# A change to a kernel

A Trainium2 kernel in Tile. Each change is traced through the code before it is run; then its result is given, and at the end why.

## The inputs

The reference program's inputs, by name, type and shape:

~~~text
L0_attn_x: float32 [4, 2048, 512]
L0_attn_mu_r: float32 [512]
L0_attn_mu_k: float32 [512]
L0_attn_mu_v: float32 [512]
L0_attn_wkv_w: float32 [512]
L0_attn_wkv_u: float32 [512]
L0_attn_Wr: float32 [512, 512]
L0_attn_Wk: float32 [512, 512]
L0_attn_Wv: float32 [512, 512]
L0_attn_Wo: float32 [512, 512]
L0_ffn_W1: float32 [2048, 512]
L0_ffn_W2: float32 [512, 2048]
L0_ffn_W3: float32 [2048, 512]
~~~

## The kernel

This version passes the check below.

~~~python
from contextlib import ExitStack
import concourse.bass as bass
import concourse.tile as tile
from concourse import mybir
from concourse.bass import ds, ts
from concourse._compat import with_exitstack
F32 = mybir.dt.float32
AF = mybir.ActivationFunctionType
ALU = mybir.AluOpType
PSUM = bass.MemoryType.PSUM
DRAM = bass.MemoryType.DRAM
P = 128
H = 512
TB = 2 * H
TP = TB // P
OFF = 4
EPS = 1e-5
PP0 = -1e38
class InOrder:
    def __init__(self, tc, engine):
        self.tc, self.engine = tc, engine
    def __getattr__(self, op):
        issue = getattr(self.engine, op)
        def ordered(*args, **kwargs):
            return self.tc.keep_in_program_order(issue(*args, **kwargs))
        return ordered
@with_exitstack
def tile_rwkv_attn_hadamard_ffn(
    ctx: ExitStack,
    tc: tile.TileContext,
    x: bass.AP,
    xT: bass.AP,
    vecs: bass.AP,
    wrkv: bass.AP,
    wpart: bass.AP,
    w2: bass.AP,
    wo: bass.AP,
    had: bass.AP,
    eye: bass.AP,
    outT: bass.AP,
    n_batch: int,
):
    nc = tc.nc
    NT, C = x.shape
    F = 2 * w2.shape[1] * P
    NB = C // P
    KH = NB // 2
    NF = F // P
    NR = (NF + NB) // 2
    QR = NR // 2
    n_blocks = NT // TB
    per_batch = n_blocks // n_batch
    pe, dve, act, pool, sp = (InOrder(tc, e) for e in (nc.tensor, nc.vector, nc.scalar, nc.gpsimd, nc.sync))
    const = ctx.enter_context(tc.tile_pool(name="const", bufs=1))
    ring_a = ctx.enter_context(tc.tile_pool(name="ring_a", bufs=3))
    small = ctx.enter_context(tc.tile_pool(name="small", bufs=2))
    ps = ctx.enter_context(tc.tile_pool(name="ps", bufs=1, space=PSUM))
    dram = ctx.enter_context(tc.tile_pool(name="dram", bufs=1, space=DRAM))
    part_w = dram.tile([3 * KH + NF, P, 7, KH, P], F32, name="part_w")
    down_w = dram.tile([2, 7, KH, P, QR, P], F32, name="down_w")
    deep_w = dram.tile([5, 7, P, QR, P], F32, name="deep_w")
    stat_d = dram.tile([n_blocks, 2, TB], F32, name="stat_d")
    right = const.tile([P, 2, NR, TB], F32, name="right")
    xnT = const.tile([P, NB, OFF + TB], F32, name="xnT")
    tf = const.tile([P, 4, KH, H], F32, name="tf")
    k_sb, v_sb = (const.tile([P, NB, TB], F32, name=n) for n in ("k_sb", "v_sb"))
    pieces_w = const.tile([P, 8, QR, P], F32, name="pieces_w")
    sa, sb = (const.tile([P, OFF + TB], F32, name=n) for n in ("sa", "sb"))
    e1b, e1 = (const.tile([P, TB], F32, name=n) for n in ("e1b", "e1"))
    banks = [ps.tile([P, H], F32, name=f"bank{b}") for b in range(8)]
    turn = [0]
    NP = NF // 2
    def unit(j):
        return right[:, j // NP, j % NP, :]
    def r_of(h):
        return right[:, h // KH, NP + h % KH, :]
    def row_of(kind, h):
        return r_of(h) if kind == 0 else (k_sb, v_sb)[kind - 1][:, h, :]
    def half_ring(n, *shape):
        flat = pieces_w[:, 4 * (n % 2) : 4 * (n % 2) + 4].rearrange("p u q c -> p (u q c)")
        size = 1
        for d in shape:
            size *= d
        names = [f"d{a}" for a in range(len(shape))]
        return flat[:, 0:size].rearrange(f"p ({' '.join(names)}) -> p {' '.join(names)}", **dict(zip(names, shape)))
    def bank():
        turn[0] += 1
        return banks[(turn[0] - 1) % 8]
    x_tok = k_sb.rearrange("p b t -> p (b t)").rearrange("p (t c) -> p t c", c=C)
    spread = v_sb[:, 0:2, :]
    stage = [v_sb[:, 2 + s // 2, ts(s % 2, H)] for s in range(4)]
    u2_of = [e1b[:, ts(g, H)] for g in range(KH)]
    x22_of = [e1[:, ts(g, H)] for g in range(KH)]
    mix_of = {1: tf.rearrange("p f k t -> p (f k t)").rearrange("p (b t) -> p b t", t=TB)}
    mix_of[2], mix_of[0] = right[:, 0, 0:NB, :], right[:, 0, NB : 2 * NB, :]
    t4_of = {kind: unit(NP + n) for n, kind in enumerate((1, 2, 0))}
    vec = const.tile([P, 5, NB], F32, name="vec")
    omm = const.tile([P, 3, NB], F32, name="omm")
    weff = const.tile([P, NB], F32, name="weff")
    had_sb, eye_sb, ones = (const.tile([P, P], F32, name=n) for n in ("had_sb", "eye_sb", "ones"))
    neg_half = const.tile([P, TP], F32, name="neg_half")
    carry = const.tile([P, NB, 3], F32, name="carry")
    def load_tokens(i):
        sp.dma_start(out=x_tok, in_=x[ds(i * TB, TB), :].rearrange("(p t) c -> p t c", p=P))
    def load_channels(i, t0=0, n=TB):
        dst = xnT[:, :, OFF + t0 : OFF + t0 + n]
        sp.dma_start(out=dst, in_=xT[:, ds(i * TB + t0, n)].rearrange("(b p) t -> p b t", p=P))
    def token_statistics(key, tok):
        m = tok.shape[1]
        st = small.tile([P, TP, nc.vector.BN_STATS_DIM], F32, tag="st", name=f"st_{key}")
        mv = small.tile([P, TP, nc.vector.BN_AGGR_DIM], F32, tag="mv", name=f"mv_{key}")
        rs = small.tile([P, 2, TP], F32, tag="rs", name=f"rs_{key}")
        for t in range(m):
            dve.bn_stats(out=st[:, t, :], in_=tok[:, t, :])
        for t in range(m):
            dve.bn_aggr(out=mv[:, t, :], in_=st[:, t, :])
        dve.tensor_scalar(rs[:, 0, 0:m], mv[:, 0:m, 1], EPS, None, ALU.add)
        pool.tensor_tensor(rs[:, 0, 0:m], rs[:, 0, 0:m], neg_half[:, 0:m], ALU.pow)
        dve.scalar_tensor_tensor(rs[:, 1, 0:m], mv[:, 0:m, 0], -1.0, rs[:, 0, 0:m], ALU.mult, ALU.mult)
        return rs
    def statistics(i):
        rs = token_statistics(i, x_tok)
        sp.dma_start(out=stat_d[i].rearrange("s (p t) -> p s t", p=P), in_=rs)
        sp.dma_start(out=spread, in_=stat_d[i].unsqueeze(0).to_broadcast([P, 2, TB]))
    def token_before(i):
        if i % per_batch == 0:
            dve.memset(xnT[:, :, OFF - 1 : OFF], 0.0)
        else:
            dve.tensor_copy(xnT[:, :, OFF - 1 : OFF], xnT[:, :, OFF + TB - 1 : OFF + TB])
    def normalize():
        for b in range(NB):
            for s, op in ((0, ALU.mult), (1, ALU.add)):
                xb = xnT[:, b, OFF : OFF + TB]
                dve.tensor_tensor(xb, xb, spread[:, s, :], op)
                yield
    HT = H // P
    def load_first_tokens(t, m):
        src = x[ds(t * P, m * P), :].rearrange("(t p) c -> p t c", p=P)
        sp.dma_start(out=x_tok[:, t : t + m, :], in_=src)
    def first_statistics(half):
        return token_statistics(f"f{half}", x_tok[:, half * HT : (half + 1) * HT, :])
    def first_diagonals(half, rs):
        diag = v_sb[:, half, :].rearrange("p (s t q) -> p s t q", s=2, q=P)
        for t in range(HT):
            dve.tensor_scalar(diag[:, 0, t], eye_sb, rs[:, 0, t : t + 1], None, ALU.mult)
            act.activation(diag[:, 1, t], eye_sb, AF.Copy, scale=rs[:, 1, t : t + 1])
        return diag
    def first_spread(diag):
        pts = []
        for s in range(2):
            pts.append(bank())
            pe.matmul(pts[s], lhsT=ones, rhs=diag[:, s].rearrange("p t q -> p (t q)"), start=True, stop=True)
        return pts
    def first_normalized(half, pts):
        for b in range(NB + 1):
            if b < NB:
                xb = xnT[:, b, OFF + half * H : OFF + (half + 1) * H]
                dve.tensor_tensor(xb, xb, pts[0], ALU.mult)
                dve.tensor_tensor(xb, xb, pts[1], ALU.add)
                mix_before(1, b, half * H, H)
            if b:
                mix_here(1, b - 1, half * H, H)
    def mix_before(kind, b, t0=0, n=TB):
        m, before = mix_of[kind][:, b, t0 : t0 + n], xnT[:, b, OFF - 1 + t0 : OFF - 1 + t0 + n]
        act.activation(m, before, AF.Copy, scale=omm[:, kind, b : b + 1])
    def mix_here(kind, b, t0=0, n=TB):
        m, here = mix_of[kind][:, b, t0 : t0 + n], xnT[:, b, OFF + t0 : OFF + t0 + n]
        dve.scalar_tensor_tensor(m, here, vec[:, kind, b : b + 1], m, ALU.mult, ALU.add)
    def mixed_block(kind, b):
        mix_before(kind, b)
        mix_here(kind, b)
    def mixed(kind):
        for b in range(NB):
            mixed_block(kind, b)
    def load_square(i, kind):
        t = half_ring({1: 0, 2: 1, 0: 0}[kind], NB, C)
        sp.dma_start(out=t, in_=wrkv[kind])
        return t
    def projected(kind, w, h, half):
        pt = bank()
        for b in range(NB):
            pe.matmul(
                pt, lhsT=w[:, b, ts(h, P)], rhs=mix_of[kind][:, b, ts(half, H)], start=(b == 0), stop=(b == NB - 1)
            )
        dst = row_of(kind, h)[:, ts(half, H)]
        if kind == 0:
            act.activation(dst, pt, AF.Tanh, scale=0.5)
        else:
            act.copy(dst, pt)
    def wkv(h):
        w_h, u_h = weff[:, h : h + 1], vec[:, 4, h : h + 1]
        r, k, v = (row_of(kind, h) for kind in range(3))
        a0, a1, b0, b1 = sa[:, OFF - 1 : OFF - 1 + TB], sa[:, OFF : OFF + TB], sb[:, OFF - 1 : OFF - 1 + TB], sb[:, OFF : OFF + TB]
        first_a, first_b, last_a, last_b = a0[:, 0:1], b0[:, 0:1], a1[:, TB - 1 : TB], b1[:, TB - 1 : TB]
        tt, stt, scan, copy = dve.tensor_tensor, dve.scalar_tensor_tensor, dve.tensor_tensor_scan, dve.tensor_copy
        cy = [carry[:, h, n : n + 1] for n in range(3)]
        def exp(t):
            act.activation(t, t, AF.Exp)
        copy(first_a, cy[0])
        scan(a1, w_h.to_broadcast([P, TB]), k, first_a, ALU.add, ALU.max)
        tt(b1, k, a1, ALU.subtract)
        yield
        stt(e1b, a0, w_h, a1, ALU.add, ALU.subtract)
        stt(e1, k, u_h, a0, ALU.add, ALU.max)
        stt(k, k, u_h, e1, ALU.add, ALU.subtract)
        tt(e1, a0, e1, ALU.subtract)
        copy(cy[0], last_a)
        yield
        exp(b1)
        exp(e1b)
        yield
        copy(first_a, cy[1])
        tt(a1, b1, v, ALU.mult)
        scan(a1, e1b, a1, first_a, ALU.mult, ALU.add)
        copy(cy[1], last_a)
        yield
        exp(k)
        exp(e1)
        yield
        copy(first_b, cy[2])
        scan(b1, e1b, b1, first_b, ALU.mult, ALU.add)
        copy(cy[2], last_b)
        tt(v, k, v, ALU.mult)
        yield
        num, den = e1, e1b
        tt(den, e1, b0, ALU.mult)
        tt(den, den, k, ALU.add)
        dve.reciprocal(den[:, 0:H], den[:, 0:H])
        yield
        dve.reciprocal(den[:, H:TB], den[:, H:TB])
        yield
        tt(num, e1, a0, ALU.mult)
        tt(num, num, v, ALU.add)
        stt(r, r, 1.0, num, ALU.add, ALU.mult)
        stt(r, r, 0.5, den, ALU.mult, ALU.mult)
        yield
    def quarters(m, first):
        return [m[:, kh * KH : (kh + 1) * KH, first + t * H : first + (t + 1) * H] for kh in range(2) for t in range(2)]
    def by_tile(t):
        return t.rearrange("p (k t) -> p k t", t=H)
    b11, b12, b21, b22 = quarters(xnT, OFF)
    t1, t2, t3, t4 = (tf[:, n] for n in range(4))
    def token_forms():
        sub = ALU.subtract
        pool.tensor_tensor(t1, b12, b11, sub)
        pool.tensor_tensor(t2, b22, t1, sub)
        pool.tensor_tensor(t3, b22, b12, sub)
        pool.tensor_tensor(t4, b21, t2, sub)
    def mix_forms(kind):
        m11, m12, m21, m22 = quarters(mix_of[kind], 0)
        if kind == 1:
            f1, f2 = (by_tile(s[:, OFF : OFF + TB]) for s in (sa, sb))
        else:
            slot = half_ring({2: 1, 0: 0}[kind], 2, KH, H)
            f1, f2 = slot[:, 0], slot[:, 1]
        f4 = by_tile(t4_of[kind])
        right_of[kind] = (m11, m21, m22, f1, f2, m12, f4)
        for out, x, y in ((f1, m12, m11), (f2, m22, f1), (m12, m22, m12), (f4, m21, f2)):
            dve.tensor_tensor(out, x, y, ALU.subtract)
            yield
    right_of = {"up": (b11, b21, b22, t1, t2, t3, t4)}
    def seven(key, w, right, tail, on11, on22, on12):
        m11, m21, m22, f1, f2, f3, f4 = right
        def product(pt, form, right, start):
            for b in range(KH):
                pe.matmul(
                    pt, lhsT=w[:, form, b, :], rhs=right[:, b, :], start=start and b == 0, stop=b == KH - 1,
                    skip_group_check=True,
                )
        s5 = small.tile([P, H], F32, tag="s5", name=f"s5_{key}")
        pa, pf, pb, pc, pd = (bank() for _ in range(5))
        product(pa, 0, m11, True)
        act.copy(pb, pa)
        product(pf, 4, f1, True)
        act.copy(s5, pf)
        product(pb, 5, f2, False)
        act.copy(pc, pb)
        for f in tail:
            f()
        product(pa, 1, m21, False)
        on11(pa)
        product(pb, 3, f3, False)
        act.copy(pd, pb)
        on22(pa, pb, s5)
        product(pc, 6, m22, False)
        on12(pc, s5)
        product(pd, 2, f4, False)
        return pb, pc, pd
    def seven_forms(t, a11, a12, a22, a21):
        sub = ALU.subtract
        pool.tensor_tensor(t[1], a21, a22, ALU.add)
        pool.tensor_tensor(t[2], t[1], a11, sub)
        pool.tensor_tensor(t[3], a12, t[2], sub)
        pool.tensor_tensor(t[0], a11, a21, sub)
    def forms_in(t):
        seven_forms([t[:, n] for n in range(3, 7)], *(t[:, n] for n in range(4)))
    def load_parts(i, n):
        t = ring_a.tile([P, 7, KH, P], F32, tag="a", name=f"part_{i}_{n}")
        if is_first(i, n):
            sp.dma_start(out=t[:, 0:4], in_=wpart[n])
            forms_in(t)
        else:
            sp.dma_start(out=t, in_=part_w[n])
        return t
    def is_first(i, n):
        return i == (1 if n < 3 * KH else 0)
    def keep_parts(i, n, t):
        if is_first(i, n):
            sp.dma_start(out=part_w[n], in_=t)
    def projected_pair(i, n, w, tail, hook):
        keep_parts(i, n, w)
        kind, g = (1, 2, 0)[n // KH], n % KH
        d11, d12, d21, d22 = (row_of(kind, mh * KH + g)[:, ts(t, H)] for mh in range(2) for t in range(2))
        def out(d, p):
            if kind == 0:
                act.activation(d, p, AF.Tanh, scale=0.5)
            else:
                act.copy(d, p)
        def on11(pa):
            out(d11, pa)
            hook()
        def on22(pa, pb, s5):
            dve.tensor_tensor(d22, pb, s5, ALU.add)
            hook()
        def on12(pc, s5):
            dve.tensor_tensor(d12, pc, s5, ALU.add)
            hook()
        pb, pc, pd = seven(f"{i}_r{n}", w, right_of[kind], tail, on11, on22, on12)
        left = [lambda: out(d21, pd)]
        if kind == 0:
            left += [lambda: out(d22, d22), lambda: out(d12, d12)]
        return left
    def up(i, j, w, tail, step):
        keep_parts(i, 3 * KH + j, w)
        h0, h1 = unit(j)[:, 0:H], unit(j)[:, H:TB]
        def on11(pa):
            act.activation(h0, pa, AF.Tanh, scale=0.5)
        def on22(pa, pb, s5):
            dve.scalar_tensor_tensor(h0, h0, 1.0, pa, ALU.add, ALU.mult)
            step()
            dve.tensor_tensor(pb, pb, s5, ALU.add)
        def on12(pc, s5):
            dve.tensor_tensor(pc, pc, s5, ALU.add)
            step()
        pb, pc, pd = seven(f"{i}_{j}", w, right_of["up"], tail, on11, on22, on12)
        return (
            lambda: act.activation(h1, pc, AF.Tanh, scale=0.5),
            lambda: dve.tensor_tensor(h0, h0, pd, ALU.mult),
            lambda: dve.scalar_tensor_tensor(h1, h1, 1.0, pc, ALU.add, ALU.mult),
            lambda: dve.tensor_tensor(h1, h1, pb, ALU.mult),
        )
    fold = [unit(NP + n) for n in range(NP)]
    def fold_load(n, m):
        for a in range(n, m):
            sp.dma_start(out=fold[a].rearrange("p (k c) -> p k c", c=C), in_=w2[:, a])
    def fold_products(n, m):
        left = []
        for part in (fold[a][:, ts(k, C)] for a in range(n, m) for k in range(2)):
            pt = bank()
            pe.matmul(pt, lhsT=had_sb, rhs=part, start=True, stop=True)
            left.append((part, pt))
        return left
    def fold_evict(left):
        for part, pt in left:
            act.mul(part, pt, 0.5 / float(F) ** 0.5)
    def fold_butterflies():
        at, spare = list(fold), e1
        s = 1
        while s < NP:
            for a in range(NP):
                if a & s:
                    continue
                xa, xb = at[a], at[a | s]
                dve.tensor_tensor(spare, xa, xb, ALU.subtract)
                dve.tensor_tensor(xa, xa, xb, ALU.add)
                at[a | s], spare = spare, xb
            s *= 2
        for a in range(NP):
            x0, x1 = at[a][:, 0:C], at[a][:, C : 2 * C]
            dve.tensor_tensor(spare[:, 0:C], x0, x1, ALU.add)
            dve.tensor_tensor(spare[:, C : 2 * C], x0, x1, ALU.subtract)
            at[a], spare = spare, at[a]
        return sorted(enumerate(at), key=lambda p: p[1] is not e1)
    def down_parts(n):
        t = half_ring(n, 7, KH, P)
        if n >= NP:
            sp.dma_start(out=t[:, 0:4], in_=wo[n - NP])
        return t
    def down_forms(j, at, t):
        n, a = at[j] if j < NP else (j, None)
        def keep(form, src):
            far = down_w[n // QR, form : form + src.shape[1], :, :, n % QR, :]
            sp.dma_start(out=far.rearrange("f g p c -> p (f g) c"), in_=src.rearrange("p f g c -> p (f g) c"))
        if n < NP:
            a = a.rearrange("p (k m g c) -> p k m g c", k=2, m=2, c=P)
            seven_forms([t[:, f] for f in range(4)], a[:, 0, 0], a[:, 1, 0], a[:, 1, 1], a[:, 0, 1])
            for form, src in ((0, a[:, 0, 0:1]), (1, a[:, 1]), (3, t[:, 0:4])):
                keep(form, src)
        else:
            forms_in(t)
            keep(0, t)
    PARTS = ((0, 0), (1, 0), (1, 1), (0, 1))
    DEEP = (1, 4, 6, 5, 2)
    def deep_forms(m):
        t = pieces_w[:, 0:7]
        for n, (rh, g) in enumerate(PARTS):
            sp.dma_start(out=t[:, n], in_=down_w[rh, DEEP[m], g])
        forms_in(t)
        return t
    def keep_deep(m, t):
        sp.dma_start(out=deep_w[m].rearrange("f p q c -> p f q c"), in_=t)
    def plain(form):
        return [("plain", form, PARTS[n]) for n in (0, 1, 3, 2)]
    def deep(m, *which):
        return [("deep", m, n) for n in which]
    order = (0, 1, 4, 6, 5, 3, 2)
    whole_program = [p for form in order for p in plain(form)]
    p1 = plain(0)
    program = [p1[0], p1[1], *deep(0, 0, 1), p1[2], *deep(0, 2), p1[3], *deep(0, 3, 4, 5), *deep(1, 0), *deep(0, 6)]
    for m, n in ((1, 1), (2, 0), (1, 2), (2, 1), (1, 3), (1, 4), (2, 2), (1, 5), (2, 3), (2, 4), (2, 5), (1, 6), (2, 6)):
        program += deep(m, n)
    for m, n in ((3, 0), (3, 1), (4, 0), (3, 2), (4, 1), (3, 3), (3, 4), (4, 2), (3, 5), (4, 3), (4, 4), (3, 6), (4, 5)):
        program += deep(m, n)
    p7 = plain(3)
    program += [p7[0], *deep(4, 6), *p7[1:]]
    DEEP_AT = (0, 4, 5, 6, 1, 3, 2)
    def piece(i, u):
        return pieces_w[:, (u + 4 - len(program if i else whole_program)) % 8]
    def load_piece(i, u):
        pieces = program if i else whole_program
        if u < len(pieces):
            kind, form, n = pieces[u]
            src = down_w[n[0], form, n[1]] if kind == "plain" else deep_w[form, DEEP_AT[n]]
            sp.dma_start(out=piece(i, u), in_=src)
    whole, lo, hi = slice(0, H), slice(0, H // 2), slice(H // 2, H)
    x11, x12, x22 = stage[0:2], stage[2:4], x22_of
    x21 = x11
    def quarter(kh, half, rh, cols):
        return right[:, kh, rh * QR : (rh + 1) * QR, ds(half * H + cols.start, cols.stop - cols.start)]
    def parts_of(kh, half):
        return [quarter(kh, half, rh, cols) for rh in range(2) for cols in (lo, hi)]
    def difference(out, x0, x1):
        dve.tensor_tensor(out, x0, x1, ALU.subtract)
    def differences(out, x0, x1):
        for o, p0, p1 in zip(out, x0, x1):
            difference(o, p0, p1)
    def add(slot, pt, cols=whole):
        dve.tensor_tensor(slot[:, cols], pt[:, cols], slot[:, cols], ALU.add)
    class Down:
        def __init__(self, i):
            self.i, self.u = i, 0
        def at(self, mh, g, half):
            return ts(mh * KH + g, P), ds(self.i * TB + half * H, H)
        def residual(self, slots, mh, half):
            for g in range(KH):
                c, t = self.at(mh, g, half)
                sp.dma_start(out=slots[g], in_=xT[c, t])
        def store(self, slot, mh, g, half, cols=whole):
            c, t = self.at(mh, g, half)
            sp.dma_start(out=outT[c, t][:, cols], in_=slot[:, cols])
        def product(self, what, pt, rows, cols, start=False):
            assert what == (program if self.i else whole_program)[self.u]
            load_piece(self.i, self.u + 7)
            self.u += 1
            self.matmuls(pt, self.u - 1, rows, cols, start)
        def matmuls(self, pt, u, rows, cols, start=False):
            w = piece(self.i, u)
            for n in range(QR):
                pe.matmul(
                    pt[:, cols], lhsT=w[:, n, :], rhs=rows[:, n, :], start=start and n == 0, stop=n == QR - 1,
                    skip_group_check=True,
                )
        def plain_step(self, form, g, rh, pts, y, start=False):
            self.product(("plain", form, (rh, g)), pts[g], quarter(*y, rh, whole), whole, start and rh == 0)
        def plain_product(self, form, pts, y, then, start=False):
            for g in range(KH):
                for rh in range(2):
                    self.plain_step(form, g, rh, pts, y, start)
                then(g)
    def down_whole(i, advance, next_parts):
        d = Down(i)
        y11, y12, y21, y22 = (parts_of(kh, half) for kh in range(2) for half in range(2))
        pa, pb, pc = ([bank() for _ in range(KH)] for _ in range(3))
        s5 = [small.tile([P, H], F32, tag="s5", name=f"s5_{i}_d{g}") for g in range(KH)]
        d.residual(x11, 0, 0)
        d.plain_product(0, pa, (0, 0), lambda g: act.copy(pb[g], pa[g]), True)
        differences(y11, y12, y11)
        advance(1)
        next_parts()
        def c11(g):
            add(x11[g], pa[g])
            d.store(x11[g], 0, g, 0)
        d.plain_product(1, pa, (1, 0), c11)
        d.residual(x12, 0, 1)
        d.residual(x22, 1, 1)
        advance(8)
        d.plain_product(4, pc, (0, 0), lambda g: act.copy(s5[g], pc[g]), True)
        differences(y12, y22, y12)
        for g in range(KH):
            add(x22[g], s5[g])
        advance(4)
        d.plain_product(6, pc, (1, 1), lambda g: None)
        differences(y22, y22, y11)
        d.plain_product(5, pb, (1, 1), lambda g: act.copy(u2_of[g], pb[g]))
        differences(y21, y21, y22)
        for g in range(KH):
            add(x12[g], pc[g])
            add(x12[g], u2_of[g])
            d.store(x12[g], 0, g, 1)
        d.residual(x21, 1, 0)
        advance(3)
        def c22(g):
            add(x22[g], pb[g])
            d.store(x22[g], 1, g, 1)
        d.plain_product(3, pb, (0, 1), c22)
        advance(7)
        def c21(g):
            add(x21[g], pb[g])
            d.store(x21[g], 1, g, 0)
        d.plain_product(2, pb, (1, 0), c21)
    class Deep:
        def __init__(self, down, m, banks_of, rights, slots):
            self.m = m
            self.down, (self.a, self.b, self.f), self.q, self.t = down, banks_of, rights, slots
            self.s5 = small.tile([P, H // 2], F32, tag="s5", name=f"s5_{down.i}_d{m}")
        def clear(self):
            for pt in (self.a, self.f):
                act.activation(pt[:, lo], had_sb.unsqueeze(1).to_broadcast([P, 2, P]), AF.Copy, scale=0.0)
        def forms(self, *which):
            q11, q12, q21, q22 = self.q
            t1, t2, t3, t4 = self.t
            for n in which:
                difference(*((t1, q12, q11), (t2, q22, t1), (t3, q22, q12), (t4, q21, t2))[n])
        def step(self, *which):
            q11, q12, q21, q22 = self.q
            t1, t2, t3, t4 = self.t
            a, b, f = self.a, self.b, self.f
            for n in which:
                pt, rows, cols = (
                    (a, q11, lo), (f, t1, lo), (b, t2, hi), (a, q22, hi), (a, q21, lo), (b, t3, hi), (b, t4, lo),
                )[n]
                self.down.product(("deep", self.m, n), pt, rows, cols)
                if n == 0:
                    act.copy(b[:, hi], a[:, lo])
                elif n == 1:
                    act.copy(self.s5, f[:, lo])
                elif n == 2:
                    act.copy(a[:, hi], b[:, hi])
                elif n == 5:
                    act.copy(b[:, lo], b[:, hi])
        def onto(self, slots, *which):
            for g in which:
                add(slots[g], (self.a, self.b)[g])
                dve.tensor_tensor(slots[g][:, hi], slots[g][:, hi], self.s5, ALU.add)
    def down(i, advance, next_parts, last):
        d = Down(i)
        y11, y12, y21, y22 = (parts_of(kh, half) for kh in range(2) for half in range(2))
        pa = [bank() for _ in range(KH)]
        sets = [[bank() for _ in range(3)] for _ in range(2)]
        free = [s.rearrange("p f k c -> p (f k c)")[:, 0 : QR * (H // 2)].rearrange("p (q t) -> p q t", q=QR) for s in (
            ring_a.tile([P, 7, KH, P], F32, tag="a", name=f"right_{i}_{n}") for n in range(3))]
        k_flat, tf_flat = k_sb.rearrange("p b t -> p (b t)"), tf.rearrange("p f k t -> p (f k t)")
        in_k, in_tf = (
            [flat[:, ds(n * QR * H // 2, QR * H // 2)].rearrange("p (q t) -> p q t", q=QR) for n in range(3)]
            for flat in (k_flat, tf_flat)
        )
        d0 = Deep(d, 0, sets[0], y21, [*free, in_tf[0]])
        d1 = Deep(d, 1, sets[1], y11, [*in_k, in_tf[1]])
        d2 = Deep(d, 2, sets[0], y22, [*free, in_tf[2]])
        d3 = Deep(d, 3, sets[1], y22, [*in_k, y22[2]])
        d4 = Deep(d, 4, sets[0], y21, [*free, y21[2]])
        def forms(out, x0, x1, n):
            difference(out[n], x0[n], x1[n])
        def first(g, rh):
            d.plain_step(0, g, rh, pa, (0, 0), True)
        d.residual(x11, 0, 0)
        d.residual(x12, 0, 1)
        d.residual(x22, 1, 1)
        d0.clear()
        d0.forms(0, 1, 2, 3)
        first(0, 0)
        first(0, 1)
        d1.clear()
        add(x11[0], pa[0])
        advance(1)
        d0.step(0, 1)
        first(1, 0)
        for n in (0, 1):
            forms(y11, y12, y11, n)
        d1.forms(0)
        d0.step(2)
        for n in (0, 1):
            forms(y12, y22, y12, n)
        first(1, 1)
        add(x11[1], pa[1])
        for g in range(KH):
            act.copy(u2_of[g], pa[g])
        for n in (2, 3):
            forms(y11, y12, y11, n)
        d1.forms(1)
        d0.step(3, 4)
        d0.onto(x11, 0)
        d1.forms(2, 3)
        d0.step(5)
        d1.step(0)
        d0.step(6)
        for n in (2, 3):
            forms(y12, y22, y12, n)
        d2.forms(0)
        d0.onto(x11, 1)
        d2.clear()
        d2.forms(1)
        d1.step(1)
        d2.step(0)
        d2.forms(2, 3)
        d1.step(2)
        d2.step(1)
        d1.step(3, 4)
        for n in (0, 1):
            forms(y22, y22, y11, n)
        for g in range(KH):
            d.store(x11[g], 0, g, 0)
        d1.onto(x12, 0)
        d1.onto(x22, 0)
        d2.step(2)
        d3.forms(0)
        d1.step(5)
        advance(2)
        d2.step(3)
        forms(y22, y22, y11, 3)
        d2.step(4)
        forms(y22, y22, y11, 2)
        d2.onto(x12, 0)
        d.residual(x21, 1, 0)
        d2.step(5)
        d3.clear()
        for n in (0, 1):
            forms(y21, y21, y22, n)
        d1.step(6)
        d1.onto(x12, 1)
        d1.onto(x22, 1)
        d2.step(6)
        d2.onto(x12, 1)
        d3.step(0)
        d4.clear()
        d3.step(1)
        d3.forms(1)
        d4.forms(0)
        d4.step(0)
        for n in (3, 2):
            forms(y21, y21, y22, n)
        d3.step(2)
        d4.forms(1)
        d4.step(1)
        d3.forms(2)
        d3.step(3)
        advance(2)
        d3.step(4)
        d3.forms(3)
        d4.step(2)
        d4.forms(2)
        d3.onto(u2_of, 0)
        act.copy(pa[0], u2_of[0])
        d3.step(5)
        def c12(g):
            add(x12[g], u2_of[g])
            d.store(x12[g], 0, g, 1)
        c12(0)
        d4.step(3)
        advance(2)
        d4.step(4)
        d4.forms(3)
        d3.step(6)
        d3.onto(u2_of, 1)
        act.copy(pa[1], u2_of[1])
        c12(1)
        d4.step(5)
        d4.onto(x21, 0)
        d.plain_step(3, 0, 0, pa, (0, 1))
        advance(2)
        d4.step(6)
        d4.onto(x21, 1)
        next_parts()
        advance(7)
        def ends(pt, g, cols=whole):
            for slots, half in ((x22, 1), (x21, 0)):
                add(slots[g], pt, cols)
                d.store(slots[g], 1, g, half, cols)
        d.plain_step(3, 0, 1, pa, (0, 1))
        ends(pa[0], 0)
        if not last:
            for rh in range(2):
                d.plain_step(3, 1, rh, pa, (0, 1))
            ends(pa[1], 1)
            return
        other = sets[0][2]
        act.copy(other[:, hi], pa[1][:, hi])
        for pt, cols in ((pa[1], lo), (other, hi)):
            for rh in range(2):
                d.matmuls(pt, d.u + rh, quarter(0, 1, rh, cols), cols)
            ends(pt, 1, cols)
    pool.memset(neg_half, -0.5)
    pool.memset(ones, 1.0)
    load_first_tokens(0, 2)
    load_first_tokens(2, 2)
    sp.dma_start(out=had_sb, in_=had)
    sp.dma_start(out=eye_sb, in_=eye)
    sp.dma_start(out=vec, in_=vecs.rearrange("p (v c) -> p v c", v=5))
    fold_load(0, 2)
    load_channels(0, 0, H)
    fold_load(2, 4)
    w_next = load_square(0, 1)
    load_first_tokens(HT, HT)
    load_channels(0, H, H)
    fold_load(4, NP)
    act.activation(weff, vec[:, 3, :], AF.Exp)
    diag_0 = first_diagonals(0, first_statistics(0))
    dve.tensor_scalar(omm, vec[:, 0:3, :], -1.0, 1.0, ALU.mult, ALU.add)
    dve.tensor_scalar(weff, weff, -1.0, None, ALU.mult)
    token_before(0)
    left = fold_products(0, 1)
    spread_0 = first_spread(diag_0)
    left += fold_products(1, 3)
    first_normalized(0, spread_0)
    fold_evict(left)
    diag_1 = first_diagonals(1, first_statistics(1))
    pending = {}
    for i in range(n_blocks):
        last = i + 1 == n_blocks
        if i % per_batch == 0:
            dve.memset(carry[:, :, 0:1], PP0)
            dve.memset(carry[:, :, 1:3], 0.0)
        pieces = (None for h in range(NB) for _ in wkv(h))
        def step():
            next(pieces, None)
        tail = ()
        if i == 0:
            for kind, after in ((1, 2), (2, 0), (0, None)):
                w = w_next
                if after is not None:
                    w_next = load_square(i, after)
                    if kind != 1:
                        mixed(after)
                if kind == 2:
                    token_forms()
                for n in range(2 * NB):
                    if kind == 1:
                        if n == NB - 1:
                            spread_1 = first_spread(diag_1)
                        if n == NB:
                            left = fold_products(3, 5)
                            first_normalized(1, spread_1)
                            fold_evict(left)
                            mixed(2)
                        projected(kind, w, n % NB, n // NB)
                    else:
                        projected(kind, w, n // 2, n % 2)
                    if kind == 2 and n == 2:
                        fold_evict(fold_products(5, NP))
                        folded = fold_butterflies()
            parts = [load_parts(i, 3 * KH + n) for n in range(2)]
        else:
            def mix_chores(*kinds):
                for kind in kinds:
                    mix_before(kind, 0)
                    for b in range(NB):
                        if b + 1 < NB:
                            mix_before(kind, b + 1)
                        mix_here(kind, b)
                        yield
                    yield from mix_forms(kind)
            for kind in (1, 2) if i == 1 else (1,):
                next(pending[kind])
            chores, hooks = mix_chores(0) if i == 1 else mix_chores(2, 0), [0]
            for n in range(3 * KH):
                parts.append(load_parts(i, n + 2))
                if n == KH:
                    token_forms()
                def hook():
                    hooks[0] += 1
                    for _ in range(1 if i == 1 or hooks[0] % 3 else 2):
                        next(chores, None)
                    if hooks[0] in (9, 11, 12, 14, 15, 17, 18):
                        step()
                tail = projected_pair(i, n, parts.pop(0), tail, hook)
        for j in range(NF):
            if i == 0 and j < NR:
                t = down_parts(0) if j == 0 else t_next
                t_next = down_parts(j + 1) if j + 1 < NR else None
                down_forms(j, folded, t)
            if j + 2 < NF:
                parts.append(load_parts(i, 3 * KH + j + 2))
            if i == 1 and j in (3, 5, 7, 9, 11):
                keep_deep(j // 2 - 1, t)
            if i == 1 and j in (1, 3, 5, 7, 9):
                t = deep_forms(j // 2)
            if j == NF - 1:
                for u in range(7):
                    load_piece(i, u)
            tail = up(i, j, parts.pop(0), tail, step)
        for f in tail:
            f()
        for _ in pieces:
            pass
        def next_tokens():
            token_before(i + 1)
            load_channels(i + 1)
            statistics(i + 1)
            yield
            yield from normalize()
            for kind in (1, 2) if i == 0 else (1,):
                for b in range(NB):
                    mixed_block(kind, b)
                    yield
                pending[kind] = mix_forms(kind)
                for _ in range(3):
                    next(pending[kind])
                    yield
        chores = iter(()) if last else next_tokens()
        def advance(n):
            for _ in range(n):
                next(chores, None)
        def next_parts():
            if not last:
                parts.extend(load_parts(i + 1, n) for n in range(2))
        if not last:
            load_tokens(i + 1)
        if i == 0:
            down_whole(i, advance, next_parts)
        else:
            down(i, advance, next_parts, last)
def kernel(**inputs):
    import numpy as np
    import concourse.bacc as bacc
    from concourse.bass_utils import run_bass_kernel_spmd
    a = {n.split("_", 1)[1]: np.asarray(v) for n, v in inputs.items()}
    x = a["attn_x"]
    B, T, C = x.shape
    vecs = np.stack([a["attn_" + n] for n in ("mu_r", "mu_k", "mu_v", "wkv_w", "wkv_u")])
    vecs = vecs.reshape(5, C // P, P).transpose(2, 0, 1).reshape(P, 5 * (C // P))
    had = np.ones((1, 1), np.float32)
    while had.shape[0] < P:
        had = np.block([[had, had], [had, -had]])
    F, KH = a["ffn_W1"].shape[0], C // P // 2
    def square(w):
        return w.T.reshape(C // P, P, C).transpose(1, 0, 2)
    def parts(w_t):
        return w_t.reshape(2, KH, P, -1)
    w1, w3 = (parts(a["ffn_" + n].T).reshape(2, KH, P, F // P, P) for n in ("W1", "W3"))
    wup = np.stack([w1[0], w1[1], w3[1], w3[0]]).transpose(3, 2, 0, 1, 4)
    wkvr = [parts(a["attn_" + n].T).reshape(2, KH, P, 2, KH, P) for n in ("Wk", "Wv", "Wr")]
    wkvr = [np.stack([w[0, :, :, 0], w[1, :, :, 0], w[1, :, :, 1], w[0, :, :, 1]]).transpose(3, 2, 0, 1, 4) for w in wkvr]
    w2 = a["ffn_W2"].T.reshape(2, F // P // 2, P, C).transpose(2, 1, 0, 3)
    wo = parts(a["attn_Wo"].T).reshape(2, KH, P, 2, KH, P)
    wo = np.stack([wo[0, :, :, 0], wo[1, :, :, 0], wo[1, :, :, 1], wo[0, :, :, 1]]).transpose(1, 2, 0, 3, 4)
    arrays = {
        "x": x.reshape(B * T, C),
        "xT": x.reshape(B * T, C).T,
        "vecs": vecs,
        "wrkv": np.stack([square(a["attn_" + n]) for n in ("Wr", "Wk", "Wv")]),
        "wpart": np.concatenate(wkvr + [wup]),
        "w2": w2,
        "wo": wo,
        "had": had,
        "eye": np.eye(P, dtype=np.float32),
    }
    arrays = {n: np.ascontiguousarray(v) for n, v in arrays.items()}
    nc = bacc.Bacc("TRN2", target_bir_lowering=False, num_devices=1)
    args = {
        n: nc.dram_tensor(n, v.shape, mybir.dt.from_np(v.dtype), kind="ExternalInput").ap() for n, v in arrays.items()
    }
    out = nc.dram_tensor("out", (C, B * T), F32, kind="ExternalOutput").ap()
    with tile.TileContext(nc) as tc:
        tile_rwkv_attn_hadamard_ffn(tc, **args, outT=out, n_batch=B)
    r = run_bass_kernel_spmd(nc, [arrays], core_ids=[0])
    return r.results[0]["out"].T.reshape(B, T, C)
~~~

## The check

Each version is built for the chip and then run in the instruction-level simulator with its race detector on. The run must end, and the outputs must be finite and agree with the reference within bounds. A version can fail by a data race, a semaphore race, a deadlock, NaN or inf, wrong values, a read of memory that it has not written, or a refusal by the build. The simulator fills memory that was never written with NaN and refuses most reads of bytes that still belong to an earlier tile. Tile gives a tile its slot at its first write; tiles of one tag take their slots in the order in which the code first writes them, while other ready work may be reordered; a deadlock over slots is found when the kernel is built.

## Change 1, to the kernel above

~~~diff
--- before.py
+++ after.py
@@ -394,11 +394,9 @@
         if n < NP:
             a = a.rearrange("p (k m g c) -> p k m g c", k=2, m=2, c=P)
             seven_forms([t[:, f] for f in range(4)], a[:, 0, 0], a[:, 1, 0], a[:, 1, 1], a[:, 0, 1])
-            for form, src in ((0, a[:, 0, 0:1]), (1, a[:, 1]), (3, t[:, 0:4])):
-                keep(form, src)
-        else:
-            forms_in(t)
-            keep(0, t)
+            return lambda: [keep(form, src) for form, src in ((0, a[:, 0, 0:1]), (1, a[:, 1]), (3, t[:, 0:4]))]
+        forms_in(t)
+        return lambda: keep(0, t)
     PARTS = ((0, 0), (1, 0), (1, 1), (0, 1))
     DEEP = (1, 4, 6, 5, 2)
     def deep_forms(m):
@@ -784,12 +782,15 @@
                         step()
                 tail = projected_pair(i, n, parts.pop(0), tail, hook)
         for j in range(NF):
-            if i == 0 and j < NR:
-                t = down_parts(0) if j == 0 else t_next
-                t_next = down_parts(j + 1) if j + 1 < NR else None
-                down_forms(j, folded, t)
             if j + 2 < NF:
                 parts.append(load_parts(i, 3 * KH + j + 2))
+            if i == 0 and j <= NR:
+                if j:
+                    keep_down()
+                if j < NR:
+                    t = down_parts(0) if j == 0 else t_next
+                    keep_down = down_forms(j, folded, t)
+                    t_next = down_parts(j + 1) if j + 1 < NR else None
             if i == 1 and j in (3, 5, 7, 9, 11):
                 keep_deep(j // 2 - 1, t)
             if i == 1 and j in (1, 3, 5, 7, 9):
~~~

### Trace

1. The diff, hunk by hunk.
 - `down_forms`: the `keep` DMAs to `down_w` are no longer issued inside it. It returns a lambda that issues them. Buffers: `pieces_w` halves (`t`), the folded units (`a`) and DRAM `down_w`. No tag, bank or shape changes.
 - `j` loop: `load_parts` now comes before the down work. At `0 < j <= NR` the stores of trip j-1 are issued. Then come `down_forms(j)` and, after it, `down_parts(j + 1)`.

2. Sizes. `spread`, `stage`, `PARTS` and `u2_of` imply NB = 4, KH = 2 and C = 512. F is an input. NF = 16 suits `mix_of`, the `j in (... 11)` trips and the `tf` carve-outs, giving NP = 8, NR = 10, QR = 5. `half_ring` has 4*5*128 = 2560 elements per half; `down_parts` uses 7*2*128 = 1792, so it fits.

3. Do the closures bind the right objects? `n`, `a`, `t` and `keep` are locals of each `down_forms` call, and `a` is rebound before the lambda is made. `form, src` belong to the comprehension inside the lambda. The call in trip j precedes the rebinding of `keep_down`. Nothing is confused here.

4. Is every store issued once? At j = 0 there is none. Trips 1 to 10 issue the stores of 0 to 9. Trip 10 only stores, since `j < NR` is false. NF = 16 > 10, so the last is reached, before `load_piece` at j = 15. Complete.

5. Are the halves of `pieces_w` safe?
 - j = 1: stores of half 0 are issued, then forms are written to half 1.
 - j = 7: stores of trip 6 (half 0), forms in half 1, then `down_parts(8)` loads half 0 behind those stores.
 - j = 8: stores of trip 7 (half 1), `forms_in` on half 0, then `down_parts(9)` loads half 1.
 - j = 9: stores of trip 8, forms in half 1, no further load.
 - j = 10: stores of trip 9.
 Each load or overwrite of a half is written after the stores that read it. Tile derives the write-after-read wait from that order, so queue order is not relied on. The halves close.

6. The sources `a` are a different matter. Forms 0, 1 and 2 are stored straight from `a`: `(0, a[:, 0, 0:1]), (1, a[:, 1])`. What may overwrite `a` between `down_forms(j)` and the delayed store? The candidates are `right` units 8 to 15 and `e1`.

7. Where does `e1` end up? `fold_butterflies` starts with `spare = e1`, writing f for fold units.
 - s = 1: at[1] = e1, at[3] = f1, at[5] = f3, at[7] = f5, spare f7.
 - s = 2: at[2] = f7, at[3] = f2, at[6] = f1, at[7] = f6, spare f5.
 - s = 4: at[4] = f5, at[5] = f4, at[6] = f3, at[7] = f1, spare f6.
 - Last loop: at[0] = f6, at[1] = f0, then spare is e1, so at[2] = e1, at[3] = f7 and so on.
 Thus `e1` holds folded chunk n = 2. `sorted(..., key=lambda p: p[1] is not e1)` puts it first, so trip j = 0 handles it.

8. The fold units: `up(j)` writes `unit(j)`. Units 8 and above are written from j = 8 on. The store for trip 7 is issued at the start of trip 8, before `up(8)`. The units are safe, leaving `e1`.

9. Trip 0, block 0, in the new order: `load_parts`, then `down_forms(0)` (which reads `e1` into `t[:, 0:4]` correctly), then `up(0, 0, ..., step)`. No `step()` runs earlier in block 0, since the projections there take no hook. `up` calls `step()` once in `on22` and once in `on12`.
 - First piece of `wkv(0)`: `copy(first_a, cy[0])`, the scan into `a1`, `tt(b1, ...)`. `e1` is untouched.
 - Second piece: `stt(e1b, ...)`, then `stt(e1, k, u_h, a0, ALU.add, ALU.max)` and `tt(e1, a0, e1, ALU.subtract)`. All 1024 columns of `e1` are overwritten.
 Trip 1 then calls `keep_down()`, whose DMAs read `e1`. Before the change, they were issued before `up(0)`.

10. Is this a race? The DMA is written after the VectorE writes, so Tile makes it wait for them. The later `exp(e1)` in turn waits for the DMA. The accesses are ordered; the wrong data is stored. The bytes are written and of the same tile, so no read of unwritten memory occurs, and no cyclic wait is created.

11. What is stored? Column 0 of `a0` is the carry, `dve.memset(carry[:, :, 0:1], PP0)` with PP0 = -1e38. `e1` column 0 is `max(k + u, -1e38) = k + u`, then a0 - e1, about -1e38, on all 128 partitions. The other columns are moderate, since the scan's max with `k` leaves the sentinel behind. With `a` viewed as `(k m g c)`, `a[:, 0, 0:1]` covers columns 0 to 255. So `down_w[0, 0, 0, :, 2, 0]` becomes about -1e38 for every partition. Forms 1 and 2 get finite wrong weights; forms 3 to 6 are right.

12. Who consumes it? `down_whole(0)` starts with `d.plain_product(0, pa, (0, 0), ...)`, with g = 0, rh = 0, q = 2, multiplying by `right[:, 0, 2, 0:H]`, the gated activation of unit 2. Output row 0 becomes -1e38 times the sum of 128 activations. fp32 ends near 3.4e38, so a sum beyond about 3.4 in magnitude overflows. For activations of order 1, a random-sign sum is near 11; at order 0.2, its spread is near 2.3 and the largest of 512 tokens passes 3.4. The result is inf in `pa[0]`, copied to `pb` and `x11`. The input scales are not printed. With very small activations the result would be huge but finite, a gross value error.

13. Other places: moving `load_parts` forward changes only the issue order on the sync queue. The `ring_a` tiles are first written in the same sequence, and `keep_parts` is unchanged. Block 1's `deep_forms` reads `down_w` after all the stores. No bank or engine legality changes.

14. Weighing: the clobber of `e1` before its delayed store is certain on every schedule, because program order fixes it. No build or race fault is met earlier. The forecast is an overflow to inf during the first down product, from the -1e38 sentinel taken as a weight. The alternative is finite wrong values if the activations are tiny.

Verdict before the run: it produces NaN or inf (chance of passing: 2 in 100).

### Result

The version produced NaN or inf.

~~~text
NonfiniteError: unnamed has 422 nonfinite elements, 0.6439208984375%
~~~

## Trying a fix

Steps 9 to 12 already found this fault: `e1` is clobbered before its delayed store. The message's 422 nonfinite elements, 0.6439208984375%, fit overflow of only some sums from the -1e38 weights. The chunk in `e1` must be stored before `up(0)`; the other stores may stay delayed.

~~~diff
--- before.py
+++ after.py
@@ -786,5 +786,5 @@
                 parts.append(load_parts(i, 3 * KH + j + 2))
             if i == 0 and j <= NR:
-                if j:
+                if j > 1:
                     keep_down()
                 if j < NR:
@@ -792,4 +792,6 @@
                     keep_down = down_forms(j, folded, t)
                     t_next = down_parts(j + 1) if j + 1 < NR else None
+                    if j == 0:
+                        keep_down()
             if i == 1 and j in (3, 5, 7, 9, 11):
                 keep_deep(j // 2 - 1, t)
~~~

Trip 0 now issues its store before `up(0)`, so the `stt` into `e1` waits for the DMA. Trips 2 to 10 issue the stores of 1 to 9, which makes ten in all. Their sources in `right` stay intact until `up(8)`, after the store of trip 7. The third `ring_a` slot is free in trip 0, so the load ahead of the store cannot close a cycle. No space is added; a fault hidden by the first is unlikely. Chance of passing: 94 in 100.

The patched version passed the check.

The run confirms that issuing trip 0's store in trip 0 is enough; the patched version was not run on a chip. This cures the fault and gives up the delay for that one store, while the stores of trips 1 to 9 stay deferred. The cause says the chunk "must be stored before `up(0)`". The true limit is the second `step()` inside it, called in `on12`, since the first piece leaves `e1` alone.

## Why change 1 failed

The rule is that a deferred read takes the contents its source has at the new place in program order; Tile keeps that order but does not save the old contents. Before the change, `keep` ran inside `down_forms(0)`, ahead of every `step()` of the block, which protected `e1`. By the code the wrong bytes are data, so a chip would be harmed too (not run).

The trace in hindsight. Steps 6, 7 and 9 decided it and hold: forms 0 to 2 are stored straight from `a`, the first `a` is `e1`, and the second of two `step()` calls overwrites it before the delayed store. The rotation recounts the same, with at[2] = `e1` after the last loop.

Step 13 is false in one detail. In block 0 `load_parts` also calls `forms_in(t)` for the `up` parts, so moving it forward puts those Pool instructions ahead of the Pool work of `down_forms`; the change is not only in issue order on the sync queue. They write a `ring_a` tile, not the buffers of the down work, and the patched version keeps that order and passes.

Step 12 left inf or finite open because the input scales are not printed, and its activation sizes were estimates. The result settles that as overflow. Step 2 inferred NF = 16 from slices and trip lists rather than from a printed shape. Steps 5 and 8, which clear the halves and the fold units, are supported by the patched version passing with the stores of trips 1 to 9 still delayed.

To carry over. When a store is deferred through a closure, trace each source through buffer rotation to its physical buffer, and check every writer between the old and new place of issue, including work advanced by generator steps.
